# A change to a kernel

A Trainium2 kernel in Tile for eight cores. Each change is traced through the code before it is run; then its result is given, and at the end why.

## The inputs

From the reference program:

~~~python
kernel_name = 'mk_prb_d1_jaxref_r8_792660'
~~~

The reference program's inputs, by name, type and shape, before any split over the cores:

~~~text
L0_attn_resid: bfloat16 [4, 1024, 256]
L0_attn_norm_w: bfloat16 [256]
L0_attn_skip_w: bfloat16 [512, 256]
L0_attn_in_w: bfloat16 [512, 256]
L0_attn_conv_w: bfloat16 [512, 4]
L0_attn_conv_b: bfloat16 [512]
L0_attn_wd1: bfloat16 [128, 512]
L0_attn_wd2: bfloat16 [512, 128]
L0_attn_wd2_b: bfloat16 [512]
L0_attn_wB: bfloat16 [16, 512]
L0_attn_wC: bfloat16 [16, 512]
L0_attn_A_log: bfloat16 [512, 16]
L0_attn_W_D: bfloat16 [512]
L0_attn_out_w: bfloat16 [256, 512]
L0_ffn_Wr: bfloat16 [256, 8]
L0_ffn_W1: bfloat16 [8, 256, 512]
L0_ffn_V1: bfloat16 [8, 256, 512]
L0_ffn_W2: bfloat16 [8, 512, 256]
~~~

## The kernel

This version passes the check below.

~~~python
import concourse.bass as bass
import concourse.tile as tile
from concourse import mybir
from concourse.libnrt import PhysicalAddress, get_dma_mask_from_physical, logical_to_physical_core_id
F32 = mybir.dt.float32
BF16 = mybir.dt.bfloat16
U32 = mybir.dt.uint32
ACT = mybir.ActivationFunctionType
ALU = mybir.AluOpType
AX = mybir.AxisListType
ET = mybir.EngineType
L = 1024
D = 256
E = 512
EH = 256
N = 16
NE = 8
FF = 512
EPS = 1e-5
CHUNKS = [(0, 256), (256, 512), (768, 256)]
NCH = len(CHUNKS)
NG = 4
def input_shard_spec():
    return {
        "L0_attn_resid": (("core_a", "core_b"), None, None),
        "L0_attn_skip_w": ("hbm", None),
        "L0_attn_wd2": ("hbm", None),
        "L0_attn_wd2_b": ("hbm",),
        "L0_attn_A_log": ("hbm", None),
        "L0_attn_W_D": ("hbm",),
    }
def kernel(tc, ins, outs):
    from contextlib import ExitStack
    with ExitStack() as st:
        _body(tc, ins, outs, st)
def _body(tc, ins, outs, st):
    nc = tc.nc
    out = outs[0]
    x_in = ins["L0_attn_resid"]
    pid = nc.partition_id()
    j = pid % 2
    def pool(name, bufs=1):
        return st.enter_context(tc.sbuf_pool(name=name, bufs=bufs))
    def psum(name, bufs):
        return st.enter_context(tc.psum_pool(name=name, bufs=bufs))
    cp = pool("const")
    sm = pool("small", 1)
    dap = pool("dap", 10)
    hp = pool("hp", 3)
    hpp = pool("hpp", 4)
    mp = pool("moe", 2)
    wep = pool("wep", 2)
    cbp = pool("cbp", 5)
    dgp = pool("dgp", 5)
    dr = st.enter_context(tc.tile_pool(name="dram", bufs=1, space=bass.MemoryType.DRAM))
    ps_mm = psum("psmm", 2)
    ps_o = psum("pso", 2)
    ps_b = psum("psb", 2)
    ps_y = psum("psy", 2)
    yrecv = [cp.tile([128, 2, n // 2], BF16, name=f"yrecv{c}") for c, (t0, n) in enumerate(CHUNKS)]
    gath = [cp.tile([128, 8, n // 256, D], BF16, name=f"gath{c}") for c, (t0, n) in enumerate(CHUNKS)]
    ident = cp.tile([128, 128], BF16, name="ident")
    nc.vector.memset(gath[0][:], 0.0)
    nc.vector.memset(gath[2][:], 0.0)
    with tc.manual_schedule(engines={ET.Pool}):
        nc.gpsimd.memset(ident[:], 1.0)
        nc.gpsimd.affine_select(out=ident[:], in_=ident[:], compare_op=ALU.is_equal, fill=0.0,
                                base=0, pattern=[[-1, 128]], channel_multiplier=1)
        nc.gpsimd.memset(gath[1][:], 0.0)
    cc = st.enter_context(tc.collective(
        replica_groups=[list(range(8))],
        shared_outs=[t[:] for t in yrecv] + [t[:] for t in gath],
        sems=2 * NCH))
    st.enter_context(tc.manual_schedule(engines={ET.PE, ET.Activation, ET.DVE}))
    def ctile(shape, dt, name):
        return cp.tile(shape, dt, name=name)
    dma = nc.sync.dma_start
    adma = nc.scalar.dma_start
    xa = ctile([128, 8, D], BF16, "xa")
    xv = x_in[0].rearrange("(i p) d -> p i d", p=128)
    inw = ctile([128, 4, D], BF16, "inw")
    nw = ctile([128, 2], BF16, "nw")
    cw = ctile([128, 4, 4], BF16, "cw")
    alog = ctile([128, 2, N], BF16, "alog")
    cb = ctile([128, 4], BF16, "cb")
    wd1 = ctile([128, E], BF16, "wd1")
    wbc = ctile([32, E], BF16, "wbc")
    wd2 = ctile([128, 2, 128], BF16, "wd2")
    wd2b = ctile([128, 2], BF16, "wd2b")
    skw = ctile([128, 2, D], BF16, "skw")
    wD = ctile([128, 2], BF16, "wD")
    xo = ctile([128, 4, D], BF16, "xo")
    wr = ctile([128, 2, NE], BF16, "wr")
    outw = ctile([128, 2, E], BF16, "outw")
    dma(out=xa[:, 0:2, :], in_=xv[:, 0:2, :])
    adma(out=inw[:], in_=ins["L0_attn_in_w"].rearrange("(i p) d -> p i d", p=128))
    dma(out=nw[:], in_=ins["L0_attn_norm_w"].rearrange("(k p) -> p k", p=128))
    adma(out=cw[:], in_=ins["L0_attn_conv_w"].rearrange("(i p) k -> p i k", p=128))
    dma(out=xa[:, 2:8, :], in_=xv[:, 2:8, :])
    adma(out=wd1[:], in_=ins["L0_attn_wd1"][:, :])
    for c, (t0, n) in enumerate(CHUNKS):
        k = n // 256
        i0 = t0 // 256
        dma(out=xo[:, i0:i0 + k, :],
            in_=x_in[0, bass.ds(j * (n // 2) + t0, n // 2), :].rearrange("(i p) d -> p i d", p=128))
    dma(out=cb[:], in_=ins["L0_attn_conv_b"].rearrange("(i p) -> p i", p=128))
    dma(out=wbc[0:16, :], in_=ins["L0_attn_wB"][:, :])
    dma(out=wbc[16:32, :], in_=ins["L0_attn_wC"][:, :])
    dma(out=wd2[:], in_=ins["L0_attn_wd2"].rearrange("(i p) r -> p i r", p=128))
    dma(out=wd2b[:], in_=ins["L0_attn_wd2_b"].rearrange("(i p) -> p i", p=128))
    dma(out=alog[:], in_=ins["L0_attn_A_log"].rearrange("(i p) n -> p i n", p=128))
    dma(out=skw[:], in_=ins["L0_attn_skip_w"].rearrange("(i p) d -> p i d", p=128))
    dma(out=wD[:], in_=ins["L0_attn_W_D"].rearrange("(i p) -> p i", p=128))
    dma(out=wr[:], in_=ins["L0_ffn_Wr"].rearrange("(k p) e -> p k e", p=128))
    dma(out=outw[:], in_=ins["L0_attn_out_w"].rearrange("(i p) e -> p i e", p=128))
    irep = ctile([128, 128, NG], BF16, "irep")
    nc.gpsimd.memset(irep[:], 1.0)
    nc.gpsimd.affine_select(out=irep[:], in_=irep[:], compare_op=ALU.is_equal, fill=0.0,
                            base=0, pattern=[[-1, 128], [0, NG]], channel_multiplier=1)
    ones = ctile([128, 128], BF16, "ones")
    nc.vector.memset(ones[:], 1.0)
    zero = ctile([128, 512], BF16, "zero")
    nc.vector.memset(zero[:], 0.0)
    epsb = ctile([128, 1], F32, "epsb")
    nc.vector.memset(epsb[:], EPS)
    eps2b = ctile([128, 1], F32, "eps2b")
    nc.vector.memset(eps2b[:], EPS * EPS)
    iota8 = ctile([128, 4, 8], F32, "iota8")
    for e in range(8):
        nc.gpsimd.memset(iota8[:, :, e:e + 1], float(e))
    xin = ctile([128, 4, 3 + L], BF16, "xin")
    nc.gpsimd.memset(xin[:, :, 0:3], 0.0)
    def mm512():
        return ps_mm.tile([128, 512], F32, name="mm", tag="mm")
    def mmb():
        return ps_mm.tile([128, 1024], BF16, name="mmb", tag="mm")
    pw = ps_y.tile([128, 512], F32, name="pw", tag="py")
    for _ in range(10):
        nc.tensor.matmul(pw[:], lhsT=zero[:, 0:128], rhs=zero[:], start=True, stop=True)
    negA = ctile([128, 2, N], F32, "negA")
    def prep_negA():
        nc.scalar.activation(negA[:], alog[:], ACT.Exp)
        nc.vector.tensor_scalar(negA[:], negA[:], -1.0, None, op0=ALU.mult)
    mva = ctile([128, 8, 2], F32, "mva")
    s12 = ctile([128, 8], F32, "s12")
    rnT = ctile([128, 2, L], BF16, "rnT")
    rn = xa
    def stats(mv, xt, i):
        stt = sm.tile([128, nc.vector.BN_STATS_DIM], F32, name=f"bnst{i % 2}")
        nc.vector.bn_stats(stt[:], xt[:, i, :])
        nc.vector.bn_aggr(mv[:, i, :], stt[:])
    def front_stats(b0, b1):
        for i in range(b0, b1):
            stats(mva, xa, i)
    def front_sd(b0, b1):
        nc.scalar.activation(s12[:, b0:b1], mva[:, b0:b1, 1], ACT.Sqrt, bias=eps2b[:], scale=1.0 + EPS)
        nc.vector.reciprocal(s12[:, b0:b1], s12[:, b0:b1])
    def front_rn(b0, b1):
        for i in range(b0, b1):
            nc.vector.tensor_scalar(rn[:, i, :], xa[:, i, :], mva[:, i, 0:1], s12[:, i:i + 1],
                                    op0=ALU.subtract, op1=ALU.mult)
    def front_ln_b(b0, b1):
        pt = mmb()
        w = (b1 - b0) * 128
        for kk in range(2):
            for i in range(b0, b1):
                o = kk * w + (i - b0) * 128
                nc.tensor.transpose(pt[:, o:o + 128], rn[:, i, kk * 128:(kk + 1) * 128], ident[:])
        src = pt[:, 0:2 * w].rearrange("p (k t) -> p k t", k=2)
        if b0 == 0:
            nc.vector.tensor_copy(rnT[:, :, b0 * 128:b1 * 128], src)
        else:
            nc.scalar.copy(rnT[:, :, b0 * 128:b1 * 128], src)
    nwf = ctile([128, 2], F32, "nwf")
    nc.vector.tensor_copy(nwf[:], nw[:])
    cbf = ctile([128, 4], F32, "cbf")
    wd2bf = ctile([128, 2], F32, "wd2bf")
    inwT = ctile([128, 2, E], BF16, "inwT")
    skwT = ctile([128, 2, EH], BF16, "skwT")
    dcw = ctile([128, 4, 4, 128], BF16, "dcw")
    wd1T = ctile([128, 4, 128], BF16, "wd1T")
    wbcT = ctile([128, 4, 32], BF16, "wbcT")
    wd2T = ctile([128, EH], BF16, "wd2T")
    dwD = ctile([128, 2, 128], BF16, "dwD")
    def prep_inw():
        for kk in range(2):
            pt = mmb()
            for i in range(4):
                nc.tensor.transpose(pt[:, i * 128:(i + 1) * 128], inw[:, i, kk * 128:(kk + 1) * 128], ident[:])
            if kk == 0:
                nc.scalar.activation(inwT[:, kk, :], pt[:, 0:512], ACT.Copy, scale=nwf[:, kk:kk + 1])
            else:
                nc.vector.tensor_scalar(inwT[:, kk, :], pt[:, 0:512], nwf[:, kk:kk + 1], None, op0=ALU.mult)
    def prep_dcw():
        for i in range(4):
            nc.gpsimd.affine_select(out=dcw[:, i, :, :], in_=cw[:, i, :].unsqueeze(2).to_broadcast([128, 4, 128]),
                                    compare_op=ALU.is_equal, fill=0.0, base=0, pattern=[[0, 4], [-1, 128]], channel_multiplier=1)
    def prep_wd():
        nc.vector.tensor_copy(cbf[:], cb[:])
        pt = mmb()
        for i in range(4):
            nc.tensor.transpose(pt[:, i * 128:(i + 1) * 128], wd1[:, i * 128:(i + 1) * 128], ident[:])
            nc.tensor.transpose(pt[:, 512 + i * 32:512 + (i + 1) * 32], wbc[:, i * 128:(i + 1) * 128], ident[0:32, 0:32])
        nc.vector.tensor_copy(wd1T[:].rearrange("p i r -> p (i r)"), pt[:, 0:512])
        nc.vector.tensor_copy(wbcT[:].rearrange("p i r -> p (i r)"), pt[:, 512:640])
        pt = mmb()
        for i in range(2):
            nc.tensor.transpose(pt[:, i * 128:(i + 1) * 128], wd2[:, i, :], ident[:])
        nc.vector.tensor_copy(wd2T[:], pt[:, 0:256])
        nc.vector.tensor_copy(wd2bf[:], wd2b[:])
        nc.gpsimd.affine_select(out=dwD[:], in_=wD[:].unsqueeze(2).to_broadcast([128, 2, 128]),
                                compare_op=ALU.is_equal, fill=0.0, base=0, pattern=[[0, 2], [-1, 128]], channel_multiplier=1)
    def prep_skip():
        pt = mmb()
        for kk in range(2):
            for i in range(2):
                nc.tensor.transpose(pt[:, (2 * kk + i) * 128:(2 * kk + i + 1) * 128],
                                    skw[:, i, kk * 128:(kk + 1) * 128], ident[:])
        for kk in range(2):
            nc.scalar.activation(skwT[:, kk, :], pt[:, kk * 256:256 + kk * 256], ACT.Copy, scale=nwf[:, kk:kk + 1])
    carry = ctile([128, N, 2], F32, "carry")
    cdram = dr.tile([N, L], BF16, name="cdram")
    class Front:
        pass
    ft = {}
    def ftile(c, shape, dt, name):
        key = (name, c % 2)
        if key not in ft:
            ft[key] = pool(f"ft_{name}{c % 2}")
        return ft[key].tile(shape, dt, name=f"{name}{c % 2}")
    def front_steps(c):
        t0, n = CHUNKS[c]
        nb = n // 128
        fr = Front()
        fr.c = c
        steps = []
        def alloc():
            fr.xc = ftile(c, [128, 4, n], BF16, "xc")
            fr.g = ftile(c, [128, 2, n], BF16, "g")
            fr.r = ftile(c, [128, n], BF16, "r")
            fr.dl = ftile(c, [128, 2, n], F32, "dl")
            fr.ct = ftile(c, [16, n], BF16, "ct")
            fr.cbc = []
            fr.dg = []
            fr.bn = ftile(c, [128, nb, N], BF16, "bn")
            fr.u = ftile(c, [128, 2, n], BF16, "u")
            fr.uT = ftile(c, [128, nb, EH], BF16, "uT")
        def inproj(i):
            if i == 0:
                alloc()
            p = mm512()
            for kk in range(2):
                nc.tensor.matmul(p[:, 0:n], lhsT=inwT[:, kk, i * 128:(i + 1) * 128], rhs=rnT[:, kk, t0:t0 + n],
                                 start=kk == 0, stop=kk == 1)
            if c == 0 and i % 2 == 0:
                nc.vector.tensor_copy(xin[:, i, 3 + t0:3 + t0 + n], p[:, 0:n])
            else:
                nc.scalar.copy(xin[:, i, 3 + t0:3 + t0 + n], p[:, 0:n])
        def conv(i):
            p = mm512()
            for k in range(4):
                nc.tensor.matmul(p[:, 0:n], lhsT=dcw[:, i, k, :], rhs=xin[:, i, t0 + k:t0 + k + n],
                                 start=k == 0, stop=k == 3)
            nc.scalar.activation(fr.xc[:, i, :], p[:, 0:n], ACT.Silu, bias=cbf[:, i:i + 1])
        def skip(i):
            p = mm512()
            for kk in range(2):
                nc.tensor.matmul(p[:, 0:n], lhsT=skwT[:, kk, i * 128:(i + 1) * 128], rhs=rnT[:, kk, t0:t0 + n],
                                 start=kk == 0, stop=kk == 1)
            nc.scalar.activation(fr.g[:, i, :], p[:, 0:n], ACT.Silu)
        def rproj():
            p = mm512()
            for i in range(4):
                nc.tensor.matmul(p[:, 0:n], lhsT=wd1T[:, i, :], rhs=fr.xc[:, i, :], start=i == 0, stop=i == 3)
            nc.vector.tensor_copy(fr.r[:], p[:, 0:n])
        def cproj():
            p = mm512()
            for i in range(4):
                nc.tensor.matmul(p[0:16, 0:n], lhsT=wbcT[:, i, 16:32], rhs=fr.xc[:, i, :], start=i == 0, stop=i == 3)
            nc.vector.tensor_copy(fr.ct[:], p[0:16, 0:n])
            dma(out=cdram[:, t0:t0 + n], in_=fr.ct[:])
            for k in range(N // NG):
                t = cbp.tile([128, NG, n], BF16, name="cbc")
                dma(out=t[:], in_=cdram[k * NG:(k + 1) * NG, t0:t0 + n].unsqueeze(0).to_broadcast([128, NG, n]))
                fr.cbc.append(t)
        def bproj():
            p = mm512()
            for b in range(nb):
                for i in range(4):
                    nc.tensor.matmul(p[:, b * 16:(b + 1) * 16], lhsT=fr.xc[:, i, b * 128:(b + 1) * 128],
                                     rhs=wbcT[:, i, 0:16], start=i == 0, stop=i == 3)
            nc.vector.tensor_copy(fr.bn[:].rearrange("p b n -> p (b n)"), p[:, 0:nb * 16])
        def delta(i):
            p = mm512()
            nc.tensor.matmul(p[:, 0:n], lhsT=wd2T[:, i * 128:(i + 1) * 128], rhs=fr.r[:], start=True, stop=True)
            nc.scalar.activation(fr.dl[:, i, :], p[:, 0:n], ACT.Softplus, bias=wd2bf[:, i:i + 1])
        def umul():
            for i in range(2):
                nc.vector.tensor_mul(fr.u[:, i, :], fr.dl[:, i, :], fr.xc[:, bass.ds(j * 2 + i, 1), :].rearrange("p a t -> p (a t)"))
        def mkdg(k):
            t = dgp.tile([128, nb, 128, NG], BF16, name="dg")
            shp = [128, nb, 128, NG]
            nc.vector.tensor_tensor(t[:], irep[:].unsqueeze(1).to_broadcast(shp),
                                    fr.bn[:, :, k * NG:(k + 1) * NG].unsqueeze(2).to_broadcast(shp), op=ALU.mult)
            fr.dg.append(t)
        def utr():
            pt = mmb()
            for b in range(nb):
                for i in range(2):
                    nc.tensor.transpose(pt[:, b * 256 + i * 128:b * 256 + (i + 1) * 128],
                                        fr.u[:, i, b * 128:(b + 1) * 128], ident[:])
            if c == 0:
                nc.vector.tensor_copy(fr.uT[:].rearrange("p b e -> p (b e)"), pt[:, 0:nb * 256])
            else:
                nc.scalar.copy(fr.uT[:].rearrange("p b e -> p (b e)"), pt[:, 0:nb * 256])
        pre = [lambda i=i: inproj(i) for i in range(4)]
        silu = [lambda i=i: conv(i) for i in range(4)] + [lambda: skip(0), lambda: skip(1)]
        post = [rproj, lambda: delta(0), lambda: delta(1), cproj, bproj, lambda: mkdg(0), umul, utr]
        fr.mkdg = mkdg
        return fr, pre, silu, post
    y2s = [ctile([128, 2, 2, n // 2], BF16, f"y2_{c}") for c, (t0, n) in enumerate(CHUNKS)]
    class Scan:
        def __init__(self, fr):
            self.fr = fr
            self.das = {}
            self.next_exp = 0
            self.qs = {}
            self.pbs = {}
            self.acc_done = 0
            self.py = []
        def exps(self, upto):
            n = CHUNKS[self.fr.c][1]
            while self.next_exp <= min(upto, N - 1):
                p = self.next_exp
                for i in range(2):
                    da = dap.tile([128, 512], F32, name="da")
                    nc.scalar.activation(da[:, 0:n], self.fr.dl[:, i, :], ACT.Exp, scale=negA[:, i, p:p + 1])
                    self.das[p, i] = da
                self.next_exp += 1
        def dbx(self, k):
            if k in self.pbs or k >= 2 * N:
                return
            fr = self.fr
            n = CHUNKS[fr.c][1]
            p, i = k // 2, k % 2
            pb = ps_b.tile([128, 512], F32, name="pb")
            for b in range(n // 128):
                nc.tensor.matmul(pb[:, b * 128:(b + 1) * 128], lhsT=fr.uT[:, b, i * 128:(i + 1) * 128],
                                 rhs=fr.dg[p // NG][:, b, :, p % NG], start=True, stop=True)
            self.pbs[k] = pb
        def scan(self, k):
            fr = self.fr
            c = fr.c
            n = CHUNKS[c][1]
            p, i = k // 2, k % 2
            if i == 0:
                self.h = hpp.tile([128, 2, n], BF16, name="h")
            da = self.das.pop((p, i))
            nc.vector.tensor_tensor_scan(self.h[:, i, :], da[:, 0:n], self.pbs[k][:, 0:n],
                                         0.0 if c == 0 else carry[:, p, i:i + 1], ALU.mult, ALU.add)
            if i == 1:
                if p % NG == 1 and p // NG + 1 < N // NG:
                    fr.mkdg(p // NG + 1)
                h = self.h
                q = hp.tile([128, 2, n], BF16, name="q")
                nc.gpsimd.tensor_tensor(q[:], h[:], fr.cbc[p // NG][:, p % NG:p % NG + 1, :].to_broadcast([128, 2, n]), op=ALU.mult)
                if c < NCH - 1:
                    nc.gpsimd.tensor_copy(carry[:, p, :], h[:, :, n - 1])
                self.qs[p] = q
        def accum(self, upto):
            fr = self.fr
            n = CHUNKS[fr.c][1]
            while self.acc_done <= min(upto, N - 1):
                p = self.acc_done
                if p == 0:
                    for i in range(2):
                        self.py.append(ps_y.tile([128, 512], F32, name="py", tag="py"))
                        nc.tensor.matmul(self.py[i][:, 0:n], lhsT=dwD[:, i, :],
                                         rhs=fr.xc[:, bass.ds(j * 2 + i, 1), :].rearrange("p a t -> p (a t)"), start=True, stop=False)
                q = self.qs.pop(p)
                for i in range(2):
                    nc.tensor.matmul(self.py[i][:, 0:n], lhsT=ident[:], rhs=q[:, i, :], start=False, stop=p == N - 1)
                if p == N - 1:
                    for i in range(2):
                        nc.vector.tensor_tensor(y2s[fr.c][:, :, i, :], self.py[i][:, 0:n].rearrange("p (h t) -> p h t", h=2),
                                                fr.g[:, i, :].rearrange("p (h t) -> p h t", h=2), op=ALU.mult)
                self.acc_done += 1
    xnT = ctile([128, 2, 512], BF16, "xnT")
    res = ctile([128, 4, D], F32, "res")
    cmbc = ctile([128, NE, 512], BF16, "cmbc")
    mvo = ctile([128, 4, 2], F32, "mvo")
    s1o = ctile([128, 4], F32, "s1o")
    def moe_ln():
        for o, k, n in ((0, 1, 1), (2, 2, 2), (6, 1, 1)):
            d = {0: 0, 2: 1, 6: 3}[o]
            nc.vector.tensor_copy(mvo[:, d:d + n, :], mva[:, bass.ds(j * k + o, n), :])
        nc.scalar.activation(s1o[:], mvo[:, :, 1], ACT.Sqrt, bias=epsb[:])
        nc.vector.reciprocal(s1o[:], s1o[:])
    xrT = inw[:].rearrange("p (k i) d -> p k (i d)", k=2)
    lg = ctile([128, 4, NE], F32, "lg")
    ex = ctile([128, 4, NE], F32, "ex")
    def moe_prep_a():
        mv, s1 = mvo, s1o
        a1 = sm.tile([128, 4], F32, name="a1")
        b1 = sm.tile([128, 4], F32, name="b1")
        nc.vector.tensor_scalar(a1[:], s1[:], 1.0, None, op0=ALU.add)
        nc.vector.tensor_mul(b1[:], mv[:, :, 0], s1[:])
        nc.vector.tensor_scalar(b1[:], b1[:], -1.0, None, op0=ALU.mult)
        xn = ctile([128, 4, D], BF16, "xn")
        for i in range(4):
            nc.vector.tensor_scalar(xn[:, i, :], xo[:, i, :], mv[:, i, 0:1], s1[:, i:i + 1],
                                    op0=ALU.subtract, op1=ALU.mult)
            nc.gpsimd.tensor_scalar(res[:, i, :], xo[:, i, :], a1[:, i:i + 1], b1[:, i:i + 1],
                                    op0=ALU.mult, op1=ALU.add)
        pt = mmb()
        for kk in range(2):
            for i in range(4):
                nc.tensor.transpose(pt[:, kk * 512 + i * 128:kk * 512 + (i + 1) * 128],
                                    xo[:, i, kk * 128:(kk + 1) * 128], ident[:])
        nc.scalar.copy(xrT, pt[:].rearrange("p (k t) -> p k t", k=2))
        pt = mmb()
        for kk in range(2):
            for i in range(4):
                nc.tensor.transpose(pt[:, kk * 512 + i * 128:kk * 512 + (i + 1) * 128],
                                    xn[:, i, kk * 128:(kk + 1) * 128], ident[:])
        nc.scalar.copy(xnT[:].rearrange("p k t -> p (k t)"), pt[:])
    def moe_prep_b():
        mv, s1 = mvo, s1o
        p = mm512()
        for kk in range(2):
            nc.tensor.matmul(p[:, 32:40], lhsT=ones[:], rhs=wr[:, kk, :], start=kk == 0, stop=kk == 1)
        for i in range(4):
            for kk in range(2):
                nc.tensor.matmul(p[:, i * 8:(i + 1) * 8], lhsT=xrT[:, kk, i * 128:(i + 1) * 128], rhs=wr[:, kk, :],
                                 start=kk == 0, stop=kk == 1)
        pc = sm.tile([128, 5, NE], F32, name="pc")
        nc.vector.tensor_copy(pc[:].rearrange("p a e -> p (a e)"), p[:, 0:40])
        bc = [128, 4, NE]
        t = sm.tile(bc, F32, name="lgt")
        nc.vector.tensor_tensor(t[:], pc[:, 4:5, :].to_broadcast(bc), mv[:, :, 0:1].to_broadcast(bc), op=ALU.mult)
        nc.vector.tensor_sub(t[:], pc[:, 0:4, :], t[:])
        nc.vector.tensor_tensor(lg[:], t[:], s1[:].unsqueeze(2).to_broadcast(bc), op=ALU.mult)
        mx = sm.tile([128, 4], F32, name="mx")
        nc.vector.reduce_max(mx[:], lg[:], axis=AX.X)
        nc.vector.tensor_sub(lg[:], lg[:], mx[:].unsqueeze(2).to_broadcast(bc))
        nc.scalar.activation(ex[:], lg[:], ACT.Exp)
    def moe_prep_c():
        ng = sm.tile([128, 4, NE], F32, name="ng")
        nc.vector.tensor_scalar(ng[:], ex[:], -1.0, None, op0=ALU.mult)
        idx = sm.tile([128, 4, 8], U32, name="idx")
        m8 = sm.tile([128, 4, 8], F32, name="m8")
        for i in range(4):
            nc.vector.max(m8[:, i, :], ng[:, i, :])
            nc.vector.max_index(idx[:, i, :], m8[:, i, :], ng[:, i, :])
        idf = sm.tile([128, 4, 8], F32, name="idf")
        nc.vector.tensor_copy(idf[:], idx[:])
        ka = sm.tile([128, 4, NE], F32, name="ka")
        kb = sm.tile([128, 4, NE], F32, name="kb")
        nc.vector.tensor_tensor(ka[:], iota8[:], idf[:, :, 0:1].to_broadcast([128, 4, NE]), op=ALU.is_equal)
        nc.vector.tensor_tensor(kb[:], iota8[:], idf[:, :, 1:2].to_broadcast([128, 4, NE]), op=ALU.is_equal)
        nc.vector.tensor_add(ka[:], ka[:], kb[:])
        nc.vector.tensor_mul(ka[:], ka[:], ex[:])
        sums = sm.tile([128, 4], F32, name="sums")
        nc.vector.reduce_sum(sums[:], ka[:], axis=AX.X)
        nc.vector.reciprocal(sums[:], sums[:])
        comb = sm.tile([128, 4, NE], BF16, name="comb")
        nc.vector.tensor_tensor(comb[:], ka[:], sums[:].unsqueeze(2).to_broadcast([128, 4, NE]), op=ALU.mult)
        pt = mmb()
        for i in range(4):
            nc.tensor.transpose(pt[0:8, i * 128:(i + 1) * 128], comb[:, i, :], ident[:])
        cmT = sm.tile([8, 512], BF16, name="cmT")
        nc.vector.tensor_copy(cmT[:], pt[0:8, 0:512])
        cmd = dr.tile([8, 512], BF16, name="cmd")
        dma(out=cmd[:], in_=cmT[:])
        dma(out=cmbc[:], in_=cmd[:].unsqueeze(0).to_broadcast([128, NE, 512]))
    pos = []
    class Expert:
        def __init__(self, e):
            self.e = e
            self.sl = {}
        def load(self):
            e = self.e
            self.w1 = wep.tile([128, 2, FF], BF16, name="w1")
            self.v1 = wep.tile([128, 2, FF], BF16, name="v1")
            self.w2 = wep.tile([128, 4, D], BF16, name="w2")
            dma(out=self.w1[:], in_=ins["L0_ffn_W1"][e].rearrange("(k p) f -> p k f", p=128))
            dma(out=self.v1[:], in_=ins["L0_ffn_V1"][e].rearrange("(k p) f -> p k f", p=128))
            dma(out=self.w2[:], in_=ins["L0_ffn_W2"][e].rearrange("(k p) d -> p k d", p=128))
        def scale(self):
            self.xs = mp.tile([128, 2, 512], BF16, name="xs")
            self.hid = mp.tile([128, 4, 512], BF16, name="hid")
            for kk in range(2):
                nc.gpsimd.tensor_tensor(self.xs[:, kk, :], xnT[:, kk, :], cmbc[:, self.e, :], op=ALU.mult)
        def up(self, f):
            p = mm512()
            for kk in range(2):
                nc.tensor.matmul(p[:], lhsT=self.w1[:, kk, f * 128:(f + 1) * 128], rhs=xnT[:, kk, :], start=kk == 0, stop=kk == 1)
            self.sl[f] = mp.tile([128, 512], BF16, name="sl")
            nc.scalar.activation(self.sl[f][:], p[:], ACT.Silu)
        def gate(self, f):
            p2 = mm512()
            for kk in range(2):
                nc.tensor.matmul(p2[:], lhsT=self.v1[:, kk, f * 128:(f + 1) * 128], rhs=self.xs[:, kk, :], start=kk == 0, stop=kk == 1)
            nc.vector.tensor_tensor(self.hid[:, f, :], p2[:], self.sl.pop(f)[:], op=ALU.mult)
        def down(self, hh, t):
            e = self.e
            if e == 0 and t == 0:
                pos.append(ps_o.tile([128, 2, D], F32, name="po"))
                nc.tensor.matmul(pos[hh][:].rearrange("p t d -> p (t d)"), lhsT=zero[:, 0:128], rhs=zero[:], start=True, stop=False)
            for f in range(4):
                nc.tensor.matmul(pos[hh][:, t, :], lhsT=self.hid[:, f, (2 * hh + t) * 128:(2 * hh + t + 1) * 128],
                                 rhs=self.w2[:, f, :], start=False, stop=False, skip_group_check=True)
            if e == NE - 1 and t == 1:
                nc.tensor.matmul(pos[hh][:].rearrange("p t d -> p (t d)"), lhsT=zero[:, 0:128], rhs=zero[:], start=False, stop=True)
                nc.vector.tensor_add(res[:, 2 * hh:2 * hh + 2, :], pos[hh][:], res[:, 2 * hh:2 * hh + 2, :])
        def hv_steps(self):
            return [(lambda f=f: self.up(f), lambda f=f: self.gate(f)) for f in range(4)]
        def down_steps(self):
            return [lambda hh=hh, t=t: self.down(hh, t) for hh in range(2) for t in range(2)]
    outwT = ctile([128, 4, D], BF16, "outwT")
    def outw_prep():
        pt = mmb()
        for i in range(4):
            for dd in range(2):
                nc.tensor.transpose(pt[:, i * 256 + dd * 128:i * 256 + (dd + 1) * 128],
                                    outw[:, dd, i * 128:(i + 1) * 128], ident[:])
        nc.scalar.copy(outwT[:].rearrange("p i d -> p (i d)"), pt[:])
    fins = [ctile([128, n // 256, D], BF16, f"fin{c}") for c, (t0, n) in enumerate(CHUNKS)]
    def final(c, t):
        t0, n = CHUNKS[c]
        p = mm512()
        for i in range(2):
            nc.tensor.matmul(p[:, 0:D], lhsT=y2s[c][:, bass.ds(j, 1), i, t * 128:(t + 1) * 128].rearrange("p a t -> p (a t)"),
                             rhs=outwT[:, bass.ds(j * 2 + i, 1), :].rearrange("p a d -> p (a d)"), start=i == 0, stop=False)
        for i in range(2):
            nc.tensor.matmul(p[:, 0:D], lhsT=yrecv[c][:, i, t * 128:(t + 1) * 128],
                             rhs=outwT[:, bass.ds(j * -2 + (2 + i), 1), :].rearrange("p a d -> p (a d)"),
                             start=False, stop=i == 1)
        nc.vector.tensor_add(fins[c][:, t, :], p[:, 0:D], res[:, t0 // 256 + t, :])
    def place(arm, r):
        base = arm.logical - arm.logical % 8
        ph = logical_to_physical_core_id(base + r, arm.node_id_4, trn_type="TRN2")
        pa = PhysicalAddress.from_phys(ph)
        return pa.pnc, arm.pa.rid, get_dma_mask_from_physical(int(arm) % 128, ph)
    def exchange_y(c):
        for arm in tc.SwitchCoreId([ET.Pool], n=256):
            me = arm.logical % 8
            pnc, rid, mask = place(arm, me ^ 1)
            cc.remote_dma(yrecv[c][:], y2s[c][:, 1 - me % 2, :, :], remote_sem=cc.sems[c], pid=pnc, routing_id=rid,
                          dma_engine_mask=mask)
    def recv_y(c):
        cc.wait_inc(cc.sems[c], 16, acquire=[yrecv[c][:]])
    def send_final(cs):
        for arm in tc.SwitchCoreId([ET.Pool], n=256):
            me = arm.logical % 8
            pnc, rid, mask = place(arm, 0)
            tot = sum(bin(get_dma_mask_from_physical(
                logical_to_physical_core_id(arm.logical - me + r, arm.node_id_4, trn_type="TRN2"), int(arm) % 128)).count("1")
                for r in range(8))
            for c in cs:
                cc.remote_dma(gath[c][:, me, :, :], fins[c][:], remote_sem=cc.sems[NCH + c], pid=pnc, routing_id=rid,
                              dma_engine_mask=mask)
            if me == 0:
                for c in cs:
                    cc.wait_inc(cc.sems[NCH + c], tot, acquire=[gath[c][:]])
        for c in cs:
            t0, n = CHUNKS[c]
            for b in range(4):
                (dma if b % 2 == 0 else adma)(
                    out=out[b, t0:t0 + n, :].rearrange("(i p) d -> p i d", p=128),
                    in_=gath[c][:, 2 * b:2 * b + 2, :, :].rearrange("p r i d -> p (r i) d"))
    def emit(steps):
        for s in steps:
            s()
    def weave(sc, lo, hi, units, lag=2, lead=None, last=None):
        k = 0
        if lead is not None:
            sc.exps(lead)
        for s in range(lo, hi):
            if lead is None:
                sc.exps(s // 2 + 2)
            upto = (len(units) * (s + 1 - lo)) // (hi - lo)
            mine = units[k:upto]
            k = upto
            first = mine[0] if mine and isinstance(mine[0], tuple) else None
            if first:
                first[0]()
            sc.dbx(s)
            sc.dbx(s + 1)
            sc.scan(s)
            for u in mine:
                if isinstance(u, tuple):
                    if u is not first:
                        u[0]()
                    u[1]()
                else:
                    u()
            if s % 2 == 1:
                sc.accum(s // 2 - lag)
    ex_ = [Expert(e) for e in range(NE)]
    front_stats(0, 2)
    front_sd(0, 2)
    front_rn(0, 2)
    prep_inw()
    front_ln_b(0, 2)
    prep_dcw()
    fr0, pre, silu, post = front_steps(0)
    front_stats(2, 4)
    emit(pre)
    front_stats(4, 8)
    front_sd(2, 8)
    moe_ln()
    prep_wd()
    emit(silu[:4])
    post[0]()
    front_rn(2, 6)
    emit(post[1:3])
    prep_negA()
    emit(post[3:])
    front_rn(6, 8)
    ex_[0].load()
    ex_[1].load()
    sc0 = Scan(fr0)
    fr1, pre1, silu1, post1 = front_steps(1)
    weave(sc0, 0, 14, [lambda: front_ln_b(2, 4), lambda: front_ln_b(4, 6)] + pre1 + [prep_skip] + [moe_prep_a, moe_prep_b, moe_prep_c])
    weave(sc0, 14, 26, silu[4:] + silu1 + post1[:3], lead=12)
    weave(sc0, 26, 32, [ex_[0].scale] + post1[3:] + [outw_prep])
    sc1 = Scan(fr1)
    sc0.accum(15)
    weave(sc1, 0, 2, [ex_[1].scale])
    exchange_y(0)
    weave(sc1, 2, 10, ex_[0].hv_steps() + ex_[1].hv_steps(), lead=5)
    weave(sc1, 10, 12, [ex_[2].load, ex_[2].scale] + ex_[0].down_steps() + [ex_[3].load, ex_[3].scale] + ex_[1].down_steps())
    weave(sc1, 12, 20, ex_[2].hv_steps() + ex_[3].hv_steps(), lead=10)
    fr2, pre2, silu2, post2 = front_steps(2)
    weave(sc1, 20, 24, [ex_[4].load, ex_[4].scale] + ex_[2].down_steps() + [lambda: front_ln_b(6, 8)] + pre2
          + [ex_[5].load, ex_[5].scale] + ex_[3].down_steps())
    recv_y(0)
    weave(sc1, 24, 32, silu2 + ex_[4].hv_steps() + post2[:3], lead=15)
    emit(post2[3:])
    sc2 = Scan(fr2)
    sc1.accum(15)
    weave(sc2, 0, 4, ex_[4].down_steps() + [ex_[6].load, ex_[6].scale])
    exchange_y(1)
    weave(sc2, 4, 12, ex_[5].hv_steps() + ex_[6].hv_steps(), lead=6)
    weave(sc2, 12, 14, ex_[5].down_steps() + [ex_[7].load, ex_[7].scale])
    weave(sc2, 14, 18, ex_[7].hv_steps(), lead=9)
    recv_y(1)
    weave(sc2, 18, 24, ex_[6].down_steps() + ex_[7].down_steps())
    weave(sc2, 24, 28, [lambda: final(0, 0), lambda: final(1, 0), lambda: final(1, 1)])
    send_final([0, 1])
    weave(sc2, 28, 32, [])
    sc2.accum(15)
    exchange_y(2)
    recv_y(2)
    final(2, 0)
    send_final([2])
~~~

## The check

Each version is built for the chip and then run in the instruction-level simulator with its race detector on. The run must end, and the outputs must be finite and agree with the reference within bounds. A version can fail by a data race, a semaphore race, a deadlock, NaN or inf, wrong values, a read of memory that it has not written, or a refusal by the build. The simulator fills memory that was never written with NaN and refuses most reads of bytes that still belong to an earlier tile. Tile gives a tile its slot at its first write; tiles of one tag take their slots in the order in which the code first writes them, while other ready work may be reordered; a deadlock over slots is found when the kernel is built.

## Change 1, to the kernel above

~~~diff
--- before.py
+++ after.py
@@ -342,12 +342,14 @@
                 return
             fr = self.fr
             n = CHUNKS[fr.c][1]
-            p, i = k // 2, k % 2
+            p = k // 2
             pb = ps_b.tile([128, 512], F32, name="pb")
-            for b in range(n // 128):
-                nc.tensor.matmul(pb[:, b * 128:(b + 1) * 128], lhsT=fr.uT[:, b, i * 128:(i + 1) * 128],
-                                 rhs=fr.dg[p // NG][:, b, :, p % NG], start=True, stop=True)
-            self.pbs[k] = pb
+            for o, kk in ((0, k),) if n == 512 else ((0, 2 * p), (n, 2 * p + 1)):
+                i = kk % 2
+                for b in range(n // 128):
+                    nc.tensor.matmul(pb[:, o + b * 128:o + (b + 1) * 128], lhsT=fr.uT[:, b, i * 128:(i + 1) * 128],
+                                     rhs=fr.dg[p // NG][:, b, :, p % NG], start=True, stop=True)
+                self.pbs[kk] = pb[:, o:o + n]
         def scan(self, k):
             fr = self.fr
             c = fr.c
@@ -356,7 +358,7 @@
             if i == 0:
                 self.h = hpp.tile([128, 2, n], BF16, name="h")
             da = self.das.pop((p, i))
-            nc.vector.tensor_tensor_scan(self.h[:, i, :], da[:, 0:n], self.pbs[k][:, 0:n],
+            nc.vector.tensor_tensor_scan(self.h[:, i, :], da[:, 0:n], self.pbs[k],
                                          0.0 if c == 0 else carry[:, p, i:i + 1], ALU.mult, ALU.add)
             if i == 1:
                 if p % NG == 1 and p // NG + 1 < N // NG:
@@ -370,19 +372,31 @@
         def accum(self, upto):
             fr = self.fr
             n = CHUNKS[fr.c][1]
+            xo_ = [fr.xc[:, bass.ds(j * 2 + i, 1), :].rearrange("p a t -> p (a t)") for i in range(2)]
             while self.acc_done <= min(upto, N - 1):
                 p = self.acc_done
+                last = p == N - 1
                 if p == 0:
+                    if n == 512:
+                        ys = [ps_y.tile([128, 512], F32, name="py", tag="py") for i in range(2)]
+                        self.py = [y[:] for y in ys]
+                        for i in range(2):
+                            nc.tensor.matmul(self.py[i], lhsT=dwD[:, i, :], rhs=xo_[i], start=True, stop=False)
+                    else:
+                        y = ps_y.tile([128, 512], F32, name="py", tag="py")
+                        self.py = [y[:, 0:n], y[:, n:2 * n], y[:]]
+                        nc.tensor.matmul(y[:], lhsT=zero[:, 0:128], rhs=zero[:], start=True, stop=False)
+                        for i in range(2):
+                            nc.tensor.matmul(self.py[i], lhsT=dwD[:, i, :], rhs=xo_[i], start=False, stop=False)
+                q = self.qs.pop(p)
+                if n == 512:
                     for i in range(2):
-                        self.py.append(ps_y.tile([128, 512], F32, name="py", tag="py"))
-                        nc.tensor.matmul(self.py[i][:, 0:n], lhsT=dwD[:, i, :],
-                                         rhs=fr.xc[:, bass.ds(j * 2 + i, 1), :].rearrange("p a t -> p (a t)"), start=True, stop=False)
-                q = self.qs.pop(p)
-                for i in range(2):
-                    nc.tensor.matmul(self.py[i][:, 0:n], lhsT=ident[:], rhs=q[:, i, :], start=False, stop=p == N - 1)
-                if p == N - 1:
+                        nc.tensor.matmul(self.py[i], lhsT=ident[:], rhs=q[:, i, :], start=False, stop=last)
+                else:
+                    nc.tensor.matmul(self.py[2], lhsT=ident[:], rhs=q[:].rearrange("p i t -> p (i t)"), start=False, stop=last)
+                if last:
                     for i in range(2):
-                        nc.vector.tensor_tensor(y2s[fr.c][:, :, i, :], self.py[i][:, 0:n].rearrange("p (h t) -> p h t", h=2),
+                        nc.vector.tensor_tensor(y2s[fr.c][:, :, i, :], self.py[i].rearrange("p (h t) -> p h t", h=2),
                                                 fr.g[:, i, :].rearrange("p (h t) -> p h t", h=2), op=ALU.mult)
                 self.acc_done += 1
     xnT = ctile([128, 2, 512], BF16, "xnT")
@@ -399,80 +413,80 @@
     xrT = inw[:].rearrange("p (k i) d -> p k (i d)", k=2)
     lg = ctile([128, 4, NE], F32, "lg")
     ex = ctile([128, 4, NE], F32, "ex")
-    def moe_prep_a():
+    def moe_units():
         mv, s1 = mvo, s1o
-        a1 = sm.tile([128, 4], F32, name="a1")
-        b1 = sm.tile([128, 4], F32, name="b1")
-        nc.vector.tensor_scalar(a1[:], s1[:], 1.0, None, op0=ALU.add)
-        nc.vector.tensor_mul(b1[:], mv[:, :, 0], s1[:])
-        nc.vector.tensor_scalar(b1[:], b1[:], -1.0, None, op0=ALU.mult)
+        bc = [128, 4, NE]
         xn = ctile([128, 4, D], BF16, "xn")
-        for i in range(4):
-            nc.vector.tensor_scalar(xn[:, i, :], xo[:, i, :], mv[:, i, 0:1], s1[:, i:i + 1],
-                                    op0=ALU.subtract, op1=ALU.mult)
-            nc.gpsimd.tensor_scalar(res[:, i, :], xo[:, i, :], a1[:, i:i + 1], b1[:, i:i + 1],
-                                    op0=ALU.mult, op1=ALU.add)
-        pt = mmb()
-        for kk in range(2):
-            for i in range(4):
-                nc.tensor.transpose(pt[:, kk * 512 + i * 128:kk * 512 + (i + 1) * 128],
-                                    xo[:, i, kk * 128:(kk + 1) * 128], ident[:])
-        nc.scalar.copy(xrT, pt[:].rearrange("p (k t) -> p k t", k=2))
-        pt = mmb()
-        for kk in range(2):
-            for i in range(4):
-                nc.tensor.transpose(pt[:, kk * 512 + i * 128:kk * 512 + (i + 1) * 128],
-                                    xn[:, i, kk * 128:(kk + 1) * 128], ident[:])
-        nc.scalar.copy(xnT[:].rearrange("p k t -> p (k t)"), pt[:])
-    def moe_prep_b():
-        mv, s1 = mvo, s1o
-        p = mm512()
-        for kk in range(2):
-            nc.tensor.matmul(p[:, 32:40], lhsT=ones[:], rhs=wr[:, kk, :], start=kk == 0, stop=kk == 1)
-        for i in range(4):
+        t_ = {k: sm.tile([128, 4, NE], F32, name=k) for k in ("lgt", "ng", "m8", "idf", "ka", "kb")}
+        idx = sm.tile([128, 4, 8], U32, name="idx")
+        s_ = {k: sm.tile([128, 4], F32, name=k) for k in ("a1", "b1", "mx", "sums")}
+        pc = sm.tile([128, 5, NE], F32, name="pc")
+        comb = sm.tile([128, 4, NE], BF16, name="comb")
+        cmT = sm.tile([8, 512], BF16, name="cmT")
+        cmd = dr.tile([8, 512], BF16, name="cmd")
+        v = nc.vector
+        def tr(dst, src):
+            pt = mmb()
             for kk in range(2):
-                nc.tensor.matmul(p[:, i * 8:(i + 1) * 8], lhsT=xrT[:, kk, i * 128:(i + 1) * 128], rhs=wr[:, kk, :],
-                                 start=kk == 0, stop=kk == 1)
-        pc = sm.tile([128, 5, NE], F32, name="pc")
-        nc.vector.tensor_copy(pc[:].rearrange("p a e -> p (a e)"), p[:, 0:40])
-        bc = [128, 4, NE]
-        t = sm.tile(bc, F32, name="lgt")
-        nc.vector.tensor_tensor(t[:], pc[:, 4:5, :].to_broadcast(bc), mv[:, :, 0:1].to_broadcast(bc), op=ALU.mult)
-        nc.vector.tensor_sub(t[:], pc[:, 0:4, :], t[:])
-        nc.vector.tensor_tensor(lg[:], t[:], s1[:].unsqueeze(2).to_broadcast(bc), op=ALU.mult)
-        mx = sm.tile([128, 4], F32, name="mx")
-        nc.vector.reduce_max(mx[:], lg[:], axis=AX.X)
-        nc.vector.tensor_sub(lg[:], lg[:], mx[:].unsqueeze(2).to_broadcast(bc))
-        nc.scalar.activation(ex[:], lg[:], ACT.Exp)
-    def moe_prep_c():
-        ng = sm.tile([128, 4, NE], F32, name="ng")
-        nc.vector.tensor_scalar(ng[:], ex[:], -1.0, None, op0=ALU.mult)
-        idx = sm.tile([128, 4, 8], U32, name="idx")
-        m8 = sm.tile([128, 4, 8], F32, name="m8")
-        for i in range(4):
-            nc.vector.max(m8[:, i, :], ng[:, i, :])
-            nc.vector.max_index(idx[:, i, :], m8[:, i, :], ng[:, i, :])
-        idf = sm.tile([128, 4, 8], F32, name="idf")
-        nc.vector.tensor_copy(idf[:], idx[:])
-        ka = sm.tile([128, 4, NE], F32, name="ka")
-        kb = sm.tile([128, 4, NE], F32, name="kb")
-        nc.vector.tensor_tensor(ka[:], iota8[:], idf[:, :, 0:1].to_broadcast([128, 4, NE]), op=ALU.is_equal)
-        nc.vector.tensor_tensor(kb[:], iota8[:], idf[:, :, 1:2].to_broadcast([128, 4, NE]), op=ALU.is_equal)
-        nc.vector.tensor_add(ka[:], ka[:], kb[:])
-        nc.vector.tensor_mul(ka[:], ka[:], ex[:])
-        sums = sm.tile([128, 4], F32, name="sums")
-        nc.vector.reduce_sum(sums[:], ka[:], axis=AX.X)
-        nc.vector.reciprocal(sums[:], sums[:])
-        comb = sm.tile([128, 4, NE], BF16, name="comb")
-        nc.vector.tensor_tensor(comb[:], ka[:], sums[:].unsqueeze(2).to_broadcast([128, 4, NE]), op=ALU.mult)
-        pt = mmb()
-        for i in range(4):
-            nc.tensor.transpose(pt[0:8, i * 128:(i + 1) * 128], comb[:, i, :], ident[:])
-        cmT = sm.tile([8, 512], BF16, name="cmT")
-        nc.vector.tensor_copy(cmT[:], pt[0:8, 0:512])
-        cmd = dr.tile([8, 512], BF16, name="cmd")
-        dma(out=cmd[:], in_=cmT[:])
-        dma(out=cmbc[:], in_=cmd[:].unsqueeze(0).to_broadcast([128, NE, 512]))
+                for i in range(4):
+                    nc.tensor.transpose(pt[:, kk * 512 + i * 128:kk * 512 + (i + 1) * 128],
+                                        src[:, i, kk * 128:(kk + 1) * 128], ident[:])
+            nc.scalar.copy(dst, pt[:].rearrange("p (k t) -> p k t", k=2))
+        def u_xn():
+            for i in range(4):
+                nc.gpsimd.tensor_scalar(xn[:, i, :], xo[:, i, :], mv[:, i, 0:1], s1[:, i:i + 1],
+                                        op0=ALU.subtract, op1=ALU.mult)
+        def u_res():
+            v.tensor_scalar(s_["a1"][:], s1[:], 1.0, None, op0=ALU.add)
+            v.tensor_mul(s_["b1"][:], mv[:, :, 0], s1[:])
+            v.tensor_scalar(s_["b1"][:], s_["b1"][:], -1.0, None, op0=ALU.mult)
+            for i in range(4):
+                nc.gpsimd.tensor_scalar(res[:, i, :], xo[:, i, :], s_["a1"][:, i:i + 1], s_["b1"][:, i:i + 1],
+                                        op0=ALU.mult, op1=ALU.add)
+        def u_logits():
+            p = mm512()
+            for kk in range(2):
+                nc.tensor.matmul(p[:, 32:40], lhsT=ones[:], rhs=wr[:, kk, :], start=kk == 0, stop=kk == 1)
+            for i in range(4):
+                for kk in range(2):
+                    nc.tensor.matmul(p[:, i * 8:(i + 1) * 8], lhsT=xrT[:, kk, i * 128:(i + 1) * 128], rhs=wr[:, kk, :],
+                                     start=kk == 0, stop=kk == 1)
+            v.tensor_copy(pc[:].rearrange("p a e -> p (a e)"), p[:, 0:40])
+        def maxes():
+            for i in range(4):
+                v.max(t_["m8"][:, i, :], t_["ng"][:, i, :])
+        def idxs():
+            for i in range(4):
+                v.max_index(idx[:, i, :], t_["m8"][:, i, :], t_["ng"][:, i, :])
+        def onehots():
+            v.tensor_tensor(t_["ka"][:], iota8[:], t_["idf"][:, :, 0:1].to_broadcast(bc), op=ALU.is_equal)
+            v.tensor_tensor(t_["kb"][:], iota8[:], t_["idf"][:, :, 1:2].to_broadcast(bc), op=ALU.is_equal)
+        def combT():
+            pt = mmb()
+            for i in range(4):
+                nc.tensor.transpose(pt[0:8, i * 128:(i + 1) * 128], comb[:, i, :], ident[:])
+            v.tensor_copy(cmT[:], pt[0:8, 0:512])
+            dma(out=cmd[:], in_=cmT[:])
+            dma(out=cmbc[:], in_=cmd[:].unsqueeze(0).to_broadcast([128, NE, 512]))
+        return [
+            u_xn, lambda: tr(xrT, xo), u_logits, u_res,
+            lambda: v.tensor_tensor(t_["lgt"][:], pc[:, 4:5, :].to_broadcast(bc), mv[:, :, 0:1].to_broadcast(bc), op=ALU.mult),
+            lambda: v.tensor_sub(t_["lgt"][:], pc[:, 0:4, :], t_["lgt"][:]),
+            lambda: v.tensor_tensor(lg[:], t_["lgt"][:], s1[:].unsqueeze(2).to_broadcast(bc), op=ALU.mult),
+            lambda: v.reduce_max(s_["mx"][:], lg[:], axis=AX.X),
+            lambda: v.tensor_sub(lg[:], lg[:], s_["mx"][:].unsqueeze(2).to_broadcast(bc)),
+            lambda: nc.scalar.activation(ex[:], lg[:], ACT.Exp),
+            lambda: v.tensor_scalar(t_["ng"][:], ex[:], -1.0, None, op0=ALU.mult),
+            maxes, idxs,
+            lambda: v.tensor_copy(t_["idf"][:], idx[:]),
+            onehots,
+            lambda: v.tensor_add(t_["ka"][:], t_["ka"][:], t_["kb"][:]),
+            lambda: v.tensor_mul(t_["ka"][:], t_["ka"][:], ex[:]),
+            lambda: v.reduce_sum(s_["sums"][:], t_["ka"][:], axis=AX.X),
+            lambda: v.reciprocal(s_["sums"][:], s_["sums"][:]),
+            lambda: v.tensor_tensor(comb[:], t_["ka"][:], s_["sums"][:].unsqueeze(2).to_broadcast(bc), op=ALU.mult),
+            combT,
+        ], lambda: tr(xnT[:], xn)
     pos = []
     class Expert:
         def __init__(self, e):
@@ -578,7 +592,7 @@
             sc.exps(lead)
         for s in range(lo, hi):
             if lead is None:
-                sc.exps(s // 2 + 2)
+                sc.exps(s // 2 + 4)
             upto = (len(units) * (s + 1 - lo)) // (hi - lo)
             mine = units[k:upto]
             k = upto
@@ -622,34 +636,43 @@
     ex_[1].load()
     sc0 = Scan(fr0)
     fr1, pre1, silu1, post1 = front_steps(1)
-    weave(sc0, 0, 14, [lambda: front_ln_b(2, 4), lambda: front_ln_b(4, 6)] + pre1 + [prep_skip] + [moe_prep_a, moe_prep_b, moe_prep_c])
-    weave(sc0, 14, 26, silu[4:] + silu1 + post1[:3], lead=12)
-    weave(sc0, 26, 32, [ex_[0].scale] + post1[3:] + [outw_prep])
+    mu, xnt = moe_units()
+    f1 = [lambda: front_ln_b(2, 4), lambda: front_ln_b(4, 6)] + pre1 + [prep_skip]
+    def mix(a, b):
+        r, k = [], 0
+        for i, u in enumerate(a):
+            r.append(u)
+            upto = len(b) * (i + 1) // len(a)
+            r += b[k:upto]
+            k = upto
+        return r
+    weave(sc0, 0, 14, mix(f1, mu[:10]))
+    weave(sc0, 14, 26, mix(silu[4:] + silu1 + post1[:3], mu[10:]), lead=12)
+    weave(sc0, 26, 32, post1[3:] + [outw_prep, xnt, ex_[0].scale])
     sc1 = Scan(fr1)
     sc0.accum(15)
-    weave(sc1, 0, 2, [ex_[1].scale])
+    weave(sc1, 0, 4, [ex_[1].scale])
     exchange_y(0)
-    weave(sc1, 2, 10, ex_[0].hv_steps() + ex_[1].hv_steps(), lead=5)
-    weave(sc1, 10, 12, [ex_[2].load, ex_[2].scale] + ex_[0].down_steps() + [ex_[3].load, ex_[3].scale] + ex_[1].down_steps())
-    weave(sc1, 12, 20, ex_[2].hv_steps() + ex_[3].hv_steps(), lead=10)
+    weave(sc1, 4, 12, ex_[0].hv_steps() + ex_[1].hv_steps(), lead=7)
+    weave(sc1, 12, 15, [ex_[2].load] + ex_[0].down_steps() + [ex_[2].scale, ex_[3].load] + ex_[1].down_steps() + [ex_[3].scale])
+    weave(sc1, 15, 23, ex_[2].hv_steps() + ex_[3].hv_steps(), lead=12)
     fr2, pre2, silu2, post2 = front_steps(2)
-    weave(sc1, 20, 24, [ex_[4].load, ex_[4].scale] + ex_[2].down_steps() + [lambda: front_ln_b(6, 8)] + pre2
-          + [ex_[5].load, ex_[5].scale] + ex_[3].down_steps())
+    weave(sc1, 23, 26, [ex_[4].load] + ex_[2].down_steps() + [ex_[4].scale, lambda: front_ln_b(6, 8)] + pre2)
     recv_y(0)
-    weave(sc1, 24, 32, silu2 + ex_[4].hv_steps() + post2[:3], lead=15)
+    weave(sc1, 26, 32, silu2 + post2[:3] + [ex_[5].load] + ex_[3].down_steps() + [ex_[5].scale], lead=15)
     emit(post2[3:])
     sc2 = Scan(fr2)
     sc1.accum(15)
-    weave(sc2, 0, 4, ex_[4].down_steps() + [ex_[6].load, ex_[6].scale])
+    weave(sc2, 0, 2, [])
     exchange_y(1)
-    weave(sc2, 4, 12, ex_[5].hv_steps() + ex_[6].hv_steps(), lead=6)
-    weave(sc2, 12, 14, ex_[5].down_steps() + [ex_[7].load, ex_[7].scale])
-    weave(sc2, 14, 18, ex_[7].hv_steps(), lead=9)
+    weave(sc2, 2, 10, ex_[4].hv_steps() + ex_[5].hv_steps(), lead=5)
+    weave(sc2, 10, 14, [ex_[6].load] + ex_[4].down_steps() + [ex_[6].scale, ex_[7].load] + ex_[5].down_steps() + [ex_[7].scale])
+    weave(sc2, 14, 22, ex_[6].hv_steps() + ex_[7].hv_steps(), lead=11)
     recv_y(1)
-    weave(sc2, 18, 24, ex_[6].down_steps() + ex_[7].down_steps())
-    weave(sc2, 24, 28, [lambda: final(0, 0), lambda: final(1, 0), lambda: final(1, 1)])
+    weave(sc2, 22, 26, ex_[6].down_steps() + ex_[7].down_steps())
+    weave(sc2, 26, 29, [lambda: final(0, 0), lambda: final(1, 0), lambda: final(1, 1)])
     send_final([0, 1])
-    weave(sc2, 28, 32, [])
+    weave(sc2, 29, 32, [])
     sc2.accum(15)
     exchange_y(2)
     recv_y(2)
~~~

### Trace

1. Hunks in order.
   - `dbx`: for n=256, both halves i=0,1 of one p go in one `pb` tile (columns 0:256, 256:512) and two `pbs` keys are set.
   - `scan`: reads `self.pbs[k]`, now already an AP.
   - `accum`: for n=256, one `py` bank, opened by a zero matmul over 512 columns.
   - `moe_prep_a/b/c` become `moe_units()`, a list of 21 units plus an `xnT` transpose; `xn` moves from DVE to GpSimd.
   - `weave`: with no lead, `sc.exps(s // 2 + 4)` replaces `+ 2` (pool `dap`, 10 buffers, unchanged).
   - Schedule: new weave bounds and leads, loads and scales moved, `mix` added.

2. `dbx`, n=256. For k=0, p=0, kk=0 writes columns 0:256 and kk=1 writes 256:512, each 128-column matmul with start and stop. These are complete single matmuls, so a later `first_mm` clears bits but no data, as the Trainium skill's PSUM page states. The call with k=1 returns on `k in self.pbs`. For n=512 the loop is `((0, k),)`, one tile per k as before. The last trip, p=15, writes keys 30 and 31; k=32 returns. The scan's operand `pb[:, o:o + n]` has 256 or 512 columns, matching `da[:, 0:n]`.

3. `accum`, n=256. Does a half lose its sum? The zero matmul with start=True over `y[:]` sets all 512 columns' bits, and both `dwD` matmuls use start=False, so they add. The 512-wide identity matmul takes q as `p (i t)`, matching the columns order. There is no second start in that bank, so the sums hold. Whether the group check accepts the sub-range matmuls without `skip_group_check` is not decided by a printed line.

4. `moe_units`. `tr(xrT, xo)` writes over `inw`; its readers are the transposes in `prep_inw`, emitted before. `xn` is written by `u_xn` before `xnt` reads it, and `xnt` precedes `ex_[0].scale` in its unit list. `pc` is written in `u_logits` before `lgt`. The order `ng`, `m8`, `idx`, `idf`, `ka` holds through `mix`, which keeps both lists' order. GpSimd operands are SBUF only. Tiles are the same sizes as before.

5. `dap` with no lead. At step s, exps reach p=s//2+4, so live tiles are p to p+4: 5×2=10, exactly the pool. For s=2, `da` of p=5 needs the slots of p=0, freed by scans 0 and 1, both already emitted. It fits.

6. Lead 12 in `weave(sc0, 14, 26, ...)`. After s=13, exps reach 6+4=10, so p=7..10 hold 8 slots. p=11 takes the last two. p=12 waits for scans 14 and 15. Does a DVE instruction before scan 15 wait for later ACT work? There are 22 units over 12 steps, so step 14 takes 22//12=1 unit, `skip(0)`: matmuls and one ACT Silu, nothing on DVE. Scan 15 proceeds, its `pb` coming from PE, and ACT is released.

7. sc1. `weave(sc1, 0, 4, ...)` has no lead: at s=3, exps(1+4=5), so `next_exp`=6. Scans 0 to 3 free p=0 and 1, leaving p=2..5 in 8 slots.
   Then `weave(sc1, 4, 12, ex_[0].hv_steps() + ex_[1].hv_steps(), lead=7)` first calls exps(7). p=6 takes the last two slots. `da`(7,0) must wait for scan 4, the last reader of `da`(2,0), and `da`(7,1) for scan 5, the last reader of `da`(2,1). Six p values need 12 slots and there are 10.

8. What stands between scans 4 and 5 on DVE? At s=4, 8 units over 8 steps give `mine`=[(up(0), gate(0))], a tuple, so `first[0]()` emits `up(0)` before the scan. Its ACT instruction is `nc.scalar.activation(self.sl[f][:], p[:], ACT.Silu)`, after the four exps on ACT. Then come `sc.dbx(4)`, `sc.dbx(5)`, `sc.scan(4)`, then `u[1]()`, `gate(0)`, whose `nc.vector.tensor_tensor(..., self.sl.pop(f)[:], ...)` reads that Silu. Scan 5 is emitted only in the next trip.
   The chain is: `da`(7,1) waits for scan 5; scan 5 is behind `gate(0)` on DVE; `gate(0)` waits for Silu(0); Silu(0) is behind `da`(7,1) on ACT.

9. Can reordering break the ring? `tc.manual_schedule(engines={ET.PE, ET.Activation, ET.DVE})` is entered on the stack and keeps these engines in written order; the Trainium skill's PSUM page also has the ScalarE and VectorE queues as strict FIFO. The slot count is `pool("dap", 10)`, with `name="da"` shared by every scan, and sc0's tiles are all released before. No extra slot appears.

10. A check of the count against the passing version: `weave(sc1, 0, 2)` ended with exps(2); lead=5 at s=2 left p=1..5 live, exactly 10. Its next lead, 10 at s=12, left p=6..10, also 10. The change moves the start to p=2 with lead 7, one p too many.

11. The other leads. `weave(sc1, 15, 23, ..., lead=12)`: s=15 is i=1 of p=7, so live tiles are (7,1) and p=8..12, 11 tiles. `da`(12,1) waits for scan 15, emitted before `gate`, so that one closes. `weave(sc2, 2, 10, ..., lead=5)` leaves p=1..5, 10 tiles. `weave(sc2, 14, 22, ..., lead=11)` leaves p=7..11, 10 tiles. Only lead=7 overruns by two.

12. Weighing: the values of the PSUM packing and the split MoE units hold up. The slot ring in steps 7 and 8 does not depend on timing, since it follows from program order on ACT and DVE and ten slots. Slot deadlocks are found when the kernel is built, so it should be met before any numerical result. The remaining doubt is the group check on the `py` matmuls. The forecast is a deadlock among `da`(7,1), Silu(0), `gate(0)` and scan 5.

Verdict before the run: it deadlocks (chance of passing: 4 in 100).

### Result

The version deadlocked.

~~~text
concourse.bass_interp.DeadlockException: Deadlock detected!
Tile w1_1513 (needed by I-1516, InstDMACopy from kernel.py::500) is waiting for a slot of tag 'w1' (without tag= or offset=, a tile's tag is its name) of pool 'wep' (bufs=2); all of that tag's slots are held by w1_462, w1_468.
Tile v1_1514 (needed by I-1517, InstDMACopy from kernel.py::501) is waiting for a slot of tag 'v1' (without tag= or offset=, a tile's tag is its name) of pool 'wep' (bufs=2); all of that tag's slots are held by v1_463, v1_469.
Tile w2_1515 (needed by I-1518, InstDMACopy from kernel.py::502) is waiting for a slot of tag 'w2' (without tag= or offset=, a tile's tag is its name) of pool 'wep' (bufs=2); all of that tag's slots are held by w2_464, w2_470.
Tile xs_1548 (needed by I-1550, InstTensorTensor from kernel.py::507) is waiting for a slot of tag 'xs' (without tag= or offset=, a tile's tag is its name) of pool 'moe' (bufs=2); all of that tag's slots are held by xs_1003, xs_1075.
Tile mm_1360 (needed by I-1361, InstMatmult from kernel.py::511) is waiting for a slot of tag 'mm' (without tag= or offset=, a tile's tag is its name) of pool 'psmm' (bufs=2); all of that tag's slots are held by mm_1344, mm_1356.
Tile da_1342 (needed by I-1343, InstActivation from kernel.py::337) is waiting for a slot of tag 'da' (without tag= or offset=, a tile's tag is its name) of pool 'dap' (bufs=10); all of that tag's slots are held by da_1022, da_1024, da_1026, da_1028, da_1030, da_1053, da_1055, da_1336, da_1338, da_1340.
If the tiles on a line above must be live at the same time, raise bufs= for their tag or give some of them another tag.
Core 0, ins I-1348, InstActivation from kernel.py::513 deadlocked waiting for instruction I-1343, InstActivation from kernel.py::337 to start in instruction I-1348
Core 0, ins I-1359, InstTensorTensor from kernel.py::518 deadlocked waiting for instruction I-1348, InstActivation from kernel.py::513 to complete in instruction I-1359
[cut]
~~~

## Trying a fix

Steps 7 and 8 found it: `da_1342` is (7,1), whose `I-1343` holds up Silu `I-1348`, and `gate(0)` is `I-1359`. `lead=7` set this off. A repair must request at most ten live tiles before scan 4; p=2 to 6 is exactly ten.

~~~diff
--- before.py
+++ after.py
@@ -654,5 +654,5 @@
     weave(sc1, 0, 4, [ex_[1].scale])
     exchange_y(0)
-    weave(sc1, 4, 12, ex_[0].hv_steps() + ex_[1].hv_steps(), lead=7)
+    weave(sc1, 4, 12, ex_[0].hv_steps() + ex_[1].hv_steps(), lead=6)
     weave(sc1, 12, 15, [ex_[2].load] + ex_[0].down_steps() + [ex_[2].scale, ex_[3].load] + ex_[1].down_steps() + [ex_[3].scale])
     weave(sc1, 15, 23, ex_[2].hv_steps() + ex_[3].hv_steps(), lead=12)
~~~

With `lead=6` only p=6 is added, in two free slots, and scans 4 to 11 use p=2 to 5. Step 12 then adds p=7 to 10 beside p=6: ten again. At step 14 p=11 takes the slots of p=6. `lead=12` needs scan 15, which precedes its gate. Leads 5 and 11 in sc2 also make ten. What remains is anything the build stop hid, chiefly a check on the `py` sub-range matmuls or a value error. Chance of passing: 86 in 100.

The patched version passed the check.

The run shows that with `lead=6` no deadlock is left and that this check accepts the unchanged `py` lines; a pass does not prove each count, and the version was not run on a chip. The patch removes the wait that the message reports, giving up only the early issue of p=7's two exps, now at step 12. "A repair must request at most ten" is too strong: `weave(sc0, 14, 26, ...)` with `lead=12` asks for twelve and passes. Moving scan 5 before `gate(0)` would be another place, untested.

## Why change 1 failed

The rule, from the message and the code: on an engine that keeps its written order, a tile that waits for a slot holds up all that is written behind it there, so the instruction that releases the slot must not depend on work behind that wait. Before the change, `lead=5` ran from s=2, where p=1 to 5 filled the ten slots of `dap` exactly, so no exp there waited for a scan not yet written.

On a chip. The build stops while the instructions are being ordered, so no program exists and nothing reaches a chip.

The trace in hindsight. The forecast was right. Steps 7 and 8 decided it.

One claim in step 11 is false: "Only lead=7 overruns by two". The sc0 weave with `lead=12`, counted in step 6, also asks for 12 tiles (p=7 to 12) against 10 slots. It does no harm, because `skip(0)` is the only unit between scans 14 and 15, and it puts nothing on DVE.

Step 3 left open the group check on the shared `py` bank. The first result does not settle it; the patched version, which keeps those lines, passes. Step 9 read the effect of `manual_schedule` from its name; the wait of the Silu on the exp in the message bears it out for Activation.

To carry over. When a change moves the step at which a prefetch runs ahead, count the tiles still live there together with those it asks for. Where they exceed the pool, check that the instruction that frees the slot neither depends on work queued behind the waiting prefetch nor follows, on an engine that keeps its order, one that does.
